# A change to a kernel

A Trainium2 kernel in raw Bass. Each change is traced through the code before it is run; then its result is given, and at the end why.

## The inputs

The reference program's inputs, by name, type and shape:

~~~text
x: float32 [4, 512, 512]
ctx_2048: float32 [4, 512, 512]
mask_BxS2_bk0: bool [4, 512]
L0_attn_in_proj_w: float32 [2320, 512]
L0_attn_out_proj_w: float32 [512, 1024]
L0_attn_D: float32 [16]
L0_attn_dt_bias: float32 [16]
L0_attn_A_log: float32 [16]
L0_attn_bnorm_w: float32 [128]
L0_attn_cnorm_w: float32 [128]
L0_attn_ln_w: float32 [512]
L0_attn_ln_b: float32 [512]
L0_ffn_W_r: float32 [512, 1]
L0_ffn_b_r: float32 [1]
L0_ffn_W1: float32 [512, 2048]
L0_ffn_b1: float32 [2048]
L0_ffn_W2: float32 [2048, 512]
L0_ffn_b2: float32 [512]
L0_ffn_position_ids: int32 [4, 1024]
L0_ffn_cache_position: int32 [1024]
L1_attn_weight_qkv: float32 [768, 512]
L1_attn_weight_proj: float32 [512, 512]
L1_ffn_w1: float32 [1408, 512]
L1_ffn_w2: float32 [512, 1408]
L1_ffn_w3: float32 [1408, 512]
~~~

## The kernel

This version passes the check below. Parts that the changes do not touch are left out, as marked.

~~~python
from contextlib import ExitStack
import numpy as np
import concourse.bass as bass
from concourse import mybir
F32 = mybir.dt.float32
F32R = mybir.dt.float32r
BF16 = mybir.dt.bfloat16
F8 = mybir.dt.float8e4
U32 = mybir.dt.uint32
U8 = mybir.dt.uint8
ALU = mybir.AluOpType
ACT = mybir.ActivationFunctionType
AX = mybir.AxisListType
SIZE = {F32: 4, F32R: 4, BF16: 2, U8: 1, F8: 1}
P = 128
BATCH, SEQ, D = 4, 512, 512
NT = BATCH * SEQ // P
TPB = SEQ // P
KD = D // P
EPS = 1e-5
DI, DS, NH, HD = 1024, 128, 16, 64
DPROJ = 2 * DI + 2 * DS + NH
HG = 4
NG = NH // HG
# ... lines 25 to 28 left out
AH, AKV, AHD = 16, 4, 32
# ... lines 30 to 36 left out
ABS, QUARTERS = 8, 4
MAGIC = 1.5 * 2.0 ** 23
FP8_MAX = 448.0
HANDED_ON = {"squared": ("bc_squared", NT), "d_mean": ("bc_turned", NT), "e_mean": ("bcT_ready", NT),
             "f_mean": ("pair_done", NT), "e_centred": ("cb_ready", NT), "e_back": ("xs_ready", 2 * NT), "f_centred": ("sums_done", NT),
# ... lines 42 to 48 stand in the diff
    def __init__(self, engine, sig):
        self.engine, self.sig, self.seen = engine, sig, {}
    def wait_ge(self, name, count):
        if self.seen.get(name, 0) < count:
            self.engine.wait_ge(self.sig(name), count + HANDED_ON.get(name, (name, 0))[1])
            self.seen[name] = count
# ... lines 55 to 60 left out
class Banks:
    def __init__(self, banks, held):
        self.banks, self.held, self.now = banks, held, 0.0
        self.free = dict.fromkeys(range(len(banks)), 0.0)
        self.of, self.let_go = {}, {}
    def claim(self, w, key, name, count):
        at = min(self.free, key=self.free.get)
        if at in self.let_go:
            w.wait_ge(*self.let_go[at])
        self.let_go[at] = (name, count)
        self.of[key] = self.banks[at]
        long, after = self.held[key[0]]
        self.now += long
        self.free[at] = self.now + after
        return self.banks[at]
    def use(self, some):
        self.free = dict.fromkeys(some, self.now)
class Region:
    def __init__(self, nc, start, end):
        self.nc, self.at, self.end = nc, start, end
    def room(self, shape, dt):
        size = SIZE[dt]
        for extent in shape[1:]:
            size *= extent
        return -(-size // 32) * 32
    def one(self, name, shape, dt=F32):
        at, self.at = self.at, self.at + self.room(shape, dt)
        assert self.at <= self.end, (name, self.at, self.end)
        return self.nc.alloc_sbuf_tensor_at(name, list(shape), dt, offset=at)
    def ring(self, name, count, shape, dt=F32):
        return [self.one(f"{name}_{n}", shape, dt) for n in range(count)]
def decoder_kernel(nc, x_in, ctx_in, ctxT_in, mask_in, win_in, wout_in, d_in, dtb_in, alog_in, bw_in, cw_in,
                   lnw_in, lnb_in, wr_in, br_in, w1_in, b1_in, w2_in, b2_in, wqkv_in, wproj_in,
                   f1_in, f2_in, f3_in, out):
    with ExitStack() as top:
        signals = {}
        def sig(name):
            name = HANDED_ON.get(name, (name, 0))[0]
            if name not in signals:
                signals[name] = top.enter_context(nc.semaphore(name))
# ... lines 101 to 107 stand in the diff
            "e": (3.5, 2), "g": (0.8, 2), "h": (0.8, 3), "down": (2.4, 2)})
# ... lines 109 to 115 stand in the diff
        win_hi, win_lo = (ph.one(n, [P, KD, DPROJ], F32R) for n in ("win_hi", "win_lo"))
        win_end = ph.at
        wout_hi, wout_lo = (ph.one(n, [P, DI // P, D], F32R) for n in ("wout_hi", "wout_lo"))
# ... lines 119 to 140 stand in the diff
        y = ph.ring("y", 2, [P, DI])
        land_at.append(ph.at)
        yT_hi, yT_lo = ph.one("yT_hi", [P, DI], F32R), ph.one("yT_lo", [P, DI], F32R)
        off = ph.one("off", [P, 512])
        state = ph.one("state", [P, DI])
        land = [Region(nc, at, top_end).one(f"land_{n}", [P, KD * 512]) for n, at in enumerate(land_at)]
# ... lines 147 to 152 left out
        rounds = [lands[:n].count(lands[n]) for n in range(NP)]
# ... lines 154 to 159 stand in the diff
            return ap[:, a:b].unsqueeze(2).broadcast_to([P, b - a, HD])
# ... lines 161 to 169 left out
        route = rt.ring("route", BATCH, [P, 8, TPB])
# ... lines 171 to 184 left out
        fs, abs_sum = rt.one("fs", [P, 12]), rt.one("abs_sum", [P, 8])
# ... lines 186 to 190 left out
        ph = Region(nc, rt.at, qtmp_start)
# ... lines 192 to 195 left out
        before = ph.one("before", [P, P])
# ... lines 197 to 208 left out
        ph = Region(nc, rt.at, qtmp_start)
# ... lines 210 to 234 left out
        def spread(name, number, shape, dt=F32, parts=work):
            made = []
            for k in range(number):
                part = next(p for p in parts if p.end - p.at >= Region.room(p, shape, dt) or p is parts[-1])
# ... lines 239 to 248 left out
        at = spread("at", 1, [P, 3, BATCH * AH])[0]
# ... lines 250 to 274 left out
        PRODS, PVS, ADDS = [0], [0], [0]
# ... lines 276 to 291 left out
        def tensor_program(e):
            w = Waits(e, sig)
            def product(bank, pairs, start=True, stop=True):
                for n, (a, b) in enumerate(pairs):
                    made = e.matmul(bank, a, b, start=start and n == 0, stop=stop and n == len(pairs) - 1)
                return made
            def thrice(a_hi, a_lo, b_hi, b_lo):
                return [(a_hi, b_hi), (a_hi, b_lo), (a_lo, b_hi)]
            def turn(bank, src, n, idn):
                for k in range(n):
                    made = e.transpose(bank[:, k * P:(k + 1) * P], src[:, k * P:(k + 1) * P], idn[:])
                return made
            def turn_un(i):
# ... lines 305 to 307 left out
                turn(bank, un, KD, ident).then_inc(sig("u_turned"), 1)
            def project(i, n):
# ... lines 310 to 312 left out
                bank = banks.claim(w, (("proj0", "proj_x", "proj_x", "proj_z", "proj_z")[n], i, n), *let_go)
# ... lines 314 to 316 left out
                product(bank[:, 0:b - a], [pair for k in range(KD) for pair in thrice(
                    hi[:, k, :], lo[:, k, :], win_hi[:, k, a:b], win_lo[:, k, a:b])]).then_inc(sig("projected"), 1)
# ... lines 319 to 333 stand in the diff
                e.matmul(bank[:, 0:P], cb[:], cT[:], start=True, stop=True).then_inc(sig("pair_done"), 1)
# ... lines 335 to 348 stand in the diff
                oi, _ = order_of(m)
                bank = banks.claim(w, ("off", m, n), "off_scaled", 2 * oi + n + 1)
                w.wait_ge("bcT_ready", m + 1)
                w.wait_ge("state_ready", 2 * oi + 2)
                e.matmul(bank[:], cT[:], state[:, n * 512:(n + 1) * 512], start=True, stop=True).then_inc(
                    sig("off_done"), 1)
            def y_product(m, n):
                bank = banks.claim(w, ("y", m, n), "y_added", 2 * m + n + 1)
                w.wait_ge("xs_ready", 2 * m + 2)
                for j in range(NH // 2):
                    h = n * NH // 2 + j
                    w.wait_ge("w_ready", NG * m + h // HG + 1)
                    made = e.matmul(bank[:, j * HD:(j + 1) * HD], wgt[h // HG][:, h % HG, :],
                                    xs[m % 2][:, h * HD:(h + 1) * HD], start=True, stop=True)
                made.then_inc(sig("y_done"), 1)
            def state_product(m):
                if m % TPB == TPB - 1:
                    return
                _, si = order_of(m)
# ... lines 368 to 374 stand in the diff
                w.wait_ge("y_gated", 2 * k + n + 1)
                turn(bank, y[k % 2][:, n * 512:(n + 1) * 512], 4, ident).then_inc(sig("y_turned"), 1)
            def mix_out(k):
                bank = banks.claim(w, ("out", k), "x_mixed", k + 1)
# ... lines 379 to 386 left out
            project(0, 2)
# ... lines 388 to 393 stand in the diff
                if new:
                    project(i, 0)
                if mix:
                    turn_bc(m)
                    sums(m)
# ... lines 399 to 415 left out
                if mix:
                    y_product(m, 0)
                if new:
                    project(i, 3)
# ... lines 420 to 425 stand in the diff
                    y_product(m, 1)
                if old:
                    mix_out(k)
                if mix:
                    state_product(m)
            def turn_u(i):
                bank = banks.claim(w, ("u", i), "uT_hi", NT + i + 1)
                w.wait_ge("u_ready", NT + i + 1)
                turn(bank, b_u[i % 2], KD, ident).then_inc(sig("u_turned"), 1)
# ... lines 435 to 469 left out
            def spread_weights(n):
# ... lines 471 to 474 left out
                w.wait_ge("weighed", b + 1)
# ... lines 476 to 479 left out
            def positions(n):
# ... lines 481 to 483 left out
                bank = banks.claim(w, ("pos", b), "route_step", 7 * b + 6)
# ... lines 485 to 491 stand in the diff
                if c < TPB - 1:
                    return
                bank = banks.claim(w, ("rows", b), "gathered_lo", b + 1)
                w.wait_ge("picked", b + 1)
# ... lines 496 to 529 left out
            def ffn_up(f):
# ... lines 531 to 538 left out
                product(bank[:], pairs).then_inc(sig("up_done"), 1)
            def ffn_down(f):
                w.wait_ge("hT_lo", f + 1)
                w.wait_ge("half_lo_1", f + 1)
                for b in range(BATCH):
                    slots = slice(b * SLOTS, (b + 1) * SLOTS)
                    made = product(accs[b][:], thrice(hT_hi[f % 2][:, slots], hT_lo[f % 2][:, slots],
                                                      half_hi[1][f % 2][:], half_lo[1][f % 2][:]),
                                   start=f == 0, stop=f == KF - 1)
                made.then_inc(sig("down_done"), 1)
# ... lines 549 to 555 stand in the diff
                    ternary_total((0, 6, 13).index(f))
# ... lines 557 to 642 left out
        def vector_program(e):
            w, own = Waits(e, sig), Steps()
            def a_stats(g):
                b, first, end = groups[g]
# ... lines 647 to 672 left out
            def low_uT(i):
                w.wait_ge("uT_hi", i + 1)
                e.tensor_tensor(a_uT_lo[i % 2][:].rearrange("p k n -> p (k n)"), un[:],
                                a_uT_hi[i % 2][:].bitcast(F32).rearrange("p k n -> p (k n)"),
                                ALU.subtract).then_inc(sig("uT_lo"), 1)
            def low_piece(n):
                w.wait_ge("win_hi", n + 1)
                hi, lo, _, _ = todo[n]
                e.tensor_tensor(lo, piece_view(n), hi.bitcast(F32), ALU.subtract).then_inc(sig("win_lo"), 1)
            def dt_raw(i):
                bank = banks.of["proj0", i, 0]
# ... lines 684 to 701 stand in the diff
                bank = banks.of["bcT", m]
                w.wait_ge("bc_turned", m + 1)
# ... lines 704 to 707 left out
                e.tensor_copy(cb[:], bank[:, 0:P])
# ... lines 709 to 735 stand in the diff
                oi, _ = order_of(m)
                half = NH // 2
# ... lines 738 to 741 left out
                e.tensor_tensor(by_head(off[:]), by_head(banks.of["off", m, n][:]),
                                heads(ex[m % 2][:, 0, :], n * half, (n + 1) * half), ALU.mult).then_inc(
                    sig("off_scaled"), 1)
            def gate_y(m, n):
# ... lines 746 to 751 left out
                part = y[m % 2][:, cols]
# ... lines 753 to 755 left out
                e.tensor_tensor(part, part, zs[m % 2][:, cols], ALU.mult).then_inc(sig("y_gated"), 1)
            def gate_z(i, n):
                part = zs[i % 2][:, n * 512:(n + 1) * 512]
# ... lines 759 to 770 left out
            def add_state(m):
# ... lines 772 to 775 left out
                for n in range(2):
                    bank, part = banks.of["state", m, n], state[:, n * 512:(n + 1) * 512]
# ... lines 778 to 808 left out
# ... lines 809 to 821 stand in the diff
                if i + 1 < NT:
                    normal(i + 1)
                if mix:
                    turned_bc(m)
                if new:
                    dt_raw(i)
# ... lines 828 to 840 stand in the diff
                    low_yT(k, 0)
                if mix:
# ... lines 843 to 845 left out
                if mix:
                    weigh_pair(m, 2)
                    gate_y(m, 0)
                if new:
# ... lines 850 to 855 stand in the diff
                    gate_z(i, 1)
                if i == 1:
# ... lines 858 to 868 stand in the diff
                    add_mixed(k)
                if mix:
# ... lines 871 to 925 left out
                e.tensor_scalar(wc, wc, br[:], None, ALU.add).then_inc(sig("weighed"), 1)
# ... lines 927 to 972 left out
                e.tensor_tensor(gathered_lo[:, :, slots], banks.of["rows", b][:].rearrange("p (k s) -> p k s", k=KD),
                                gathered_hi[:, :, slots].bitcast(F32), ALU.subtract).then_inc(sig("gathered_lo"), 1)
# ... lines 975 to 1001 left out
                e.tensor_scalar(inv, inv, FP8_MAX, None, ALU.mult).then_inc(sig("scale_step"), 1)
            def memory_magic(b, n):
                part = wq[:, b].rearrange("p k n -> p (k n)")[:, n * 2 * SEQ:(n + 1) * 2 * SEQ]
# ... lines 1005 to 1288 left out
        def scalar_program(e):
            w = Waits(e, sig)
            def high_piece(n):
                w.wait_ge(f"land_{lands[n]}", 16 * (rounds[n] + 1))
                e.activation(todo[n][0], piece_view(n), ACT.Copy).then_inc(sig("win_hi"), 1)
            def scale_x(i):
# ... lines 1295 to 1297 left out
                e.activation(x[i][:], x[i][:], ACT.Identity, bias=a_rs[b % 2][:, 4, c:c + 1],
                             scale=a_rs[b % 2][:, 3, c:c + 1]).then_inc(sig("x_scaled"), 1)
            def high_uT(i):
# ... lines 1301 to 1303 left out
                e.activation(a_uT_hi[i % 2][:].rearrange("p k n -> p (k n)"), un[:], ACT.Copy).then_inc(sig("uT_hi"), 1)
# ... lines 1305 to 1321 stand in the diff
                w.wait_ge("dt_log", 3 * i + 2)
                e.activation(lg, lg, ACT.Ln, bias=1.0).then_inc(sig("dt_log"), 1)
            def keep_xs(i, n):
# ... lines 1325 to 1329 left out
                e.activation(xs[i % 2][:, n * 512:(n + 1) * 512], banks.of["proj_x", i, 1 + n][:], ACT.Copy).then_inc(
                    sig("xs_ready"), 1)
            def tanh_z(i, n):
                w.wait_ge("projected", 5 * i + 4 + n)
                if i >= 2:
                    w.wait_ge("y_gated", 2 * (i - 2) + 2)
                e.activation(zs[i % 2][:, n * 512:(n + 1) * 512], banks.of["proj_z", i, 3 + n][:], ACT.Tanh,
                             scale=0.5).then_inc(sig("z_tanh"), 1)
            def exp_sums(m):
                w.wait_ge("sums_done", m + 1)
                if m >= 2:
                    w.wait_ge("state_decayed", decay_count(m - 2))
                    w.wait_ge("off_scaled", 2 * off_count(m - 2))
# ... lines 1343 to 1348 stand in the diff
                    w.wait_ge("y_done", 2 * (m - 1) + q // 2 + 1)
                else:
                    w.wait_ge("win_lo", 5)
                w.wait_ge("decay_summed", G + 1)
                e.activation(wgt[q][:].rearrange("p a b -> p (a b)"), banks.of["decay", G][:], ACT.Exp).then_inc(
                    sig("decay_exp"), 1)
            def high_yT(k, n):
                w.wait_ge("y_turned", 2 * k + n + 1)
# ... lines 1357 to 1369 left out
            e.activation(nega[:], nega[:], ACT.Exp).then_inc(sig("nega_exp"), 1)
# ... lines 1371 to 1375 left out
            scale_x(0)
# ... lines 1377 to 1382 stand in the diff
                if mix:
# ... lines 1384 to 1404 left out
                if mix:
                    exp_decay(m, 2)
                if new:
# ... lines 1408 to 1416 stand in the diff
                if i >= 2:
                    w.wait_ge(f"{name}_rstd", 3 * (i - 2) + 1)
                w.wait_ge("squared", squared[0])
                e.activation(b_squares[:], x[i][:], ACT.Square, bias=mv[:, 1:2], accum_out=mv[:, 2:3]).then_inc(
# ... lines 1421 to 1434 left out
            def normal_v(i):
# ... lines 1436 to 1439 left out
                e.activation(u3[b % 2][:, c, :], x[i][:], ACT.Identity, bias=route[b][:, 0, c:c + 1],
                             scale=route[b][:, 1, c:c + 1]).then_inc(sig("v_ready"), 1)
# ... lines 1442 to 1537 left out
            def keep_x(i):
                b, c = divmod(i, TPB)
                w.wait_ge("kept_ready", 4 * b + 4)
                e.activation(x[i][:], x[i][:], ACT.Identity, bias=route[b][:, 0, c:c + 1],
                             scale=route[b][:, 1, c:c + 1]).then_inc(sig("x_kept"), 1)
# ... lines 1543 to 1584 left out
            def silu(n, p):
# ... lines 1586 to 1591 left out
                e.activation(f_h[n % 2][:, a:b], banks.of["g", n, p][:, 0:b - a], ACT.Silu,
                             scale=fm[n % 12][:, 4:5]).then_inc(sig("g_ready"), 1)
# ... lines 1594 to 1683 left out
        def gpsimd_program(e):
            w = Waits(e, sig)
            def diagonal(ap, start, op, pattern, slope, fill, name, n):
                e.memset(ap, start).then_inc(sig(name), 1)
                w.wait_ge(name, n + 1)
                e.affine_select(out=ap, in_=ap, compare_op=op, fill=fill, base=0, pattern=[[pattern, P]],
                                channel_multiplier=slope).then_inc(sig(name), 1)
            def stats(g):
                b, first, end = groups[g]
                r1, r2, rr, gain, shift, tmp = (a_rs[b % 2][:, n, first:end] for n in range(6))
                mean, var = a_mv[b % 2][:, first:end, 0], a_mv[b % 2][:, first:end, 1]
                half, n = mhalf[:, 0:end - first], 10 * g
# ... lines 1696 to 1709 left out
                e.tensor_tensor(r2, r2, half, ALU.pow).then_inc(sig("stat_step"), 1)
                w.wait_ge("stat_step", n + 6)
                e.tensor_tensor(rr, r1, r2, ALU.mult).then_inc(sig("stat_step"), 1)
                e.tensor_scalar(gain, r1, 1.0, 1.0, ALU.add, ALU.mult).then_inc(sig("stat_step"), 1)
# ... lines 1714 to 1716 left out
            def root_bc(i):
                s = sq[i % 2]
                w.wait_ge("bc_squared", i + 1)
                e.tensor_scalar(s[:, 0:2], s[:, 0:2], 1.0 / DS, EPS, ALU.mult, ALU.add).then_inc(sig("bc_rms"), 1)
# ... lines 1721 to 1753 stand in the diff
                    w.wait_ge("y_turned", 2 * (m - 2) + 2)
                else:
                    w.wait_ge("win_lo", 6)
                e.tensor_tensor(by_head(y[m % 2][:]), by_head(xs[m % 2][:]), heads(dvec, 0, NH), ALU.mult).then_inc(
                    sig("y_skip"), 1)
            def add_off(m, n):
# ... lines 1760 to 1765 left out
                e.tensor_tensor(y[m % 2][:, cols], y[m % 2][:, cols], off[:], ALU.add).then_inc(sig("y_off"), 1)
            def weigh_xs(m):
# ... lines 1768 to 1772 left out
                e.tensor_tensor(by_head(xs[m % 2][:]), by_head(xs[m % 2][:]), heads(ex[m % 2][:, 1, :], 0, NH),
                                ALU.mult).then_inc(sig("xs_weighted"), 1)
            diagonal(ident[:], 0.0, ALU.not_equal, -1, 1, 1.0, "consts", 0)
            e.memset(ones[:], 1.0).then_inc(sig("consts"), 1)
# ... lines 1777 to 1797 stand in the diff
                if i + 2 < NT and (i + 2) % TPB == 0:
                    stats((i + 2) // TPB + 1)
                if mix:
                    add_off(m, 0)
# ... lines 1802 to 1810 stand in the diff
                    w.wait_ge(f"{name}_rstd", 3 * i - 3)
                e.tensor_scalar(mv[:, 1:2], total, -1.0, 1.0 / D, ALU.mult, ALU.mult).then_inc(sig(f"{name}_mean"), 1)
            def row_deviation(i, name, mv, scale, shift, read):
# ... lines 1814 to 1816 left out
                e.tensor_scalar(scale, mv[:, 2:3], 1.0 / D, EPS, ALU.mult, ALU.add).then_inc(sig(f"{name}_rstd"), 1)
                w.wait_ge(f"{name}_rstd", 3 * i + 1)
                e.tensor_tensor(scale, scale, mhalf[:, 0:1], ALU.pow).then_inc(sig(f"{name}_rstd"), 1)
                w.wait_ge(f"{name}_rstd", 3 * i + 2)
                e.tensor_scalar(shift, mv[:, 1:2], scale, 1.0, ALU.mult, ALU.mult).then_inc(sig(f"{name}_rstd"), 1)
# ... lines 1822 to 1831 left out
            def keep_factors(n):
# ... lines 1833 to 1835 left out
                shift, scale, sel, acc = (route[b][:, k, :] for k in (0, 1, 4, 5))
# ... lines 1837 to 1854 left out
            def by_block(b, n, scale):
                part = wq[:, b].rearrange("p k n -> p (k n)")[:, n * 2 * SEQ:(n + 1) * 2 * SEQ]
                return part.rearrange("p (g n) -> p g n", n=P), bscale[:, b, scale, n * 2 * KD:(n + 1) * 2 * KD] \
                    .unsqueeze(2).broadcast_to([P, 2 * KD, P])
            def scale_up(b, n):
                view, scale = by_block(b, n, 2)
                w.wait_ge("scale_step", 3 * b + 3)
                w.wait_ge("scored", TPB * b + TPB)
                e.tensor_tensor(view, view, scale, ALU.mult).then_inc(sig("q_step"), 1)
# ... lines 1864 to 1867 left out
                e.tensor_tensor(half_memory(b, n), half_memory(b, n), qtmp[:], ALU.add).then_inc(sig("q_step"), 1)
# ... lines 1869 to 1872 left out
            def scale_down(b, n):
                view, scale = by_block(b, n, 3)
                w.wait_ge("q_step", 4 * (2 * b + n) + 3)
                e.tensor_tensor(view, view, scale, ALU.mult).then_inc(sig("q_step"), 1)
# ... lines 1877 to 1933 left out
            def attend_part(n, t):
                if t > n % BATCH:
                    return
                turn = PVS[n] + t - 1
# ... lines 1938 to 2173 left out
~~~

## The check

Each version is built for the chip and then run in the instruction-level simulator with its race detector on. The run must end, and the outputs must be finite and agree with the reference within bounds. A version can fail by a data race, a semaphore race, a deadlock, NaN or inf, wrong values, a read of memory that it has not written, or a refusal by the build. The simulator fills memory that was never written with NaN and refuses most reads of bytes that still belong to an earlier tile. The race detector takes semaphore waits and drains, with what follows from them, as order. Queue order serves between TensorE's matmuls and transposes, except in the row-tile case below; on another engine it does not order a compute instruction's write after an earlier compute instruction's read, whatever the distance. It also counts as data races, when nothing orders them, two engines on one PSUM bank and 32-partition quadrant, reads included; two matmuls from different row tiles of one tiling mode into one bank and quadrant; and two Pool instructions in which different Q7 cores both read or both write the same 16 partitions, the cores being counted from each operand's start partition. A wait on an engine's compute instruction covers its earlier compute instructions. Most reads of SBUF or PSUM bytes last written under another tensor's name are refused, padding included.

## Change 1, to the kernel above

~~~diff
--- before.py
+++ after.py
@@ -42,7 +42,9 @@
              "f_scale": ("ex_ready", NT), "f_rounded": ("y_skip", NT), "h_scale": ("x_scaled", NT),
              "oT_lo": ("z_ready", 2 * NT), "wproj_hi": ("yT_hi", 2 * NT), "wproj_lo": ("yT_lo", 2 * NT),
              "h_rounded": ("out_done", NT), "h_gain": ("bc_scaled", NT), "v_ready": ("y_done", 2 * NT),
-             "q_step": ("y_gated", 2 * NT), "u_mean": ("y_turned", 2 * NT), "v_mean": ("y_added", 2 * NT)}
+             "q_step": ("y_gated", 2 * NT), "u_mean": ("y_turned", 2 * NT), "v_mean": ("y_added", 2 * NT),
+             "tops_made": ("z_tanh", 2 * NT), "limits_made": ("dt_log", 3 * NT), "limits_turned": ("bc_rms", 2 * NT),
+             "scale_step": ("cum_done", NT), "weighed": ("cum_hi", NT), "picked": ("cum_lo", NT)}
 def behind(n, lags):
     return [n - lag if 0 <= n - lag < NT else None for lag in range(lags)]
 class Waits:
@@ -101,7 +103,7 @@
             return signals[name]
         banks = Banks([top.enter_context(nc.psum_tensor(f"bank{i}", [P, 512], F32)) for i in range(8)], {
             "un": (0.5, 4.5), "proj0": (1.5, 7), "proj_x": (2.8, 2), "proj_z": (2.8, 3), "bcT": (0.3, 2.5),
-            "sums": (0.6, 2), "pair": (0.3, 2), "decay": (0.6, 2.5), "off": (0.9, 3), "y": (1.8, 3), "state": (0.9, 3),
+            "sums": (0.6, 2), "cum": (0.2, 2), "pair": (0.3, 2), "decay": (0.6, 2.5), "off": (0.9, 3), "y": (1.8, 3), "state": (0.9, 3),
             "yT": (0.5, 7.5), "out": (5.5, 2), "u": (0.5, 2.5), "scores": (3.5, 3), "p": (0.5, 2), "read": (3.5, 3),
             "row": (0.6, 2), "pos": (0.5, 2), "rows": (5, 3), "place": (0.5, 2), "acc": (0, 0), "up": (2.8, 2),
             "scatter": (0.9, 2), "du": (0.5, 3), "qkv": (2.1, 2), "o": (0.5, 2), "attended": (3.5, 2), "eu": (0.5, 2), "limits": (0.3, 12), "total": (0.3, 5),
@@ -109,7 +111,7 @@
         top_end = nc.sbuf_usable_end // 32 * 32
         fixed = Region(nc, -(-nc.sbuf_base // 32) * 32, top_end)
         x = fixed.ring("x", NT, [P, D])
-        ident, ones = fixed.one("ident", [P, P]), fixed.one("ones", [P, P])
+        ident, ones = fixed.one("ident", [P, P]), fixed.one("ones", [P, 1])
         mhalf = fixed.one("mhalf", [P, 8])
         b_sum = fixed.one("b_sum", [P, NT])
         ph = Region(nc, fixed.at, top_end)
@@ -119,22 +121,25 @@
         lnw, lnb = ph.one("lnw", [P, KD]), ph.one("lnb", [P, KD])
         bw, cw, bcw = (ph.one(n, [P, 1]) for n in ("bw", "cw", "bcw"))
         dvec, dtb, nega = (ph.one(n, [P, NH]) for n in ("dvec", "dtb", "nega"))
+        upto_start = ph.at
         upto, beyond = ph.one("upto", [P, P]), ph.one("beyond", [P, P])
-        beyond_r = ph.one("beyond_r", [P, P], F32R)
+        upto_r = Region(nc, upto_start, ph.at).one("upto_r", [P, P], F32R)
+        eye_h, band, signs = ph.one("eye_h", [P, NH // 2]), ph.one("band", [P, 2 * DS // NH]), ph.one("signs", [P, 2])
         a_st = ph.one("a_st", [P, TPB, 6])
         a_mv = ph.ring("a_mv", 2, [P, TPB, 2])
         a_rs = ph.ring("a_rs", 2, [P, 6, TPB])
         un = ph.one("un", [P, D])
         a_uT_hi, a_uT_lo = (ph.ring(n, 2, [P, KD, P], F32R) for n in ("a_uT_hi", "a_uT_lo"))
-        bc = ph.ring("bc", 2, [P, 2 * DS])
+        bs, cs = ph.ring("bs", 2, [P, DS]), ph.one("cs", [P, DS])
         sq = ph.ring("sq", 2, [P, 4])
-        dt = ph.ring("dt", 2, [P, 4, NH])
-        dth = ph.ring("dth", 2, [P, NH], F32R)
+        dt = ph.ring("dt", 2, [P, 3, NH])
+        cum = ph.one("cum", [P, P], F32R)
+        cum_s = ph.ring("cum_s", 2, [P, P], F32R)
         cb, cT = ph.one("cb", [P, P]), ph.one("cT", [P, P])
         xs, zs = ph.ring("xs", 2, [P, DI]), ph.ring("zs", 2, [P, DI])
         ex = ph.ring("ex", 2, [P, 3, NH])
         land_at = [ph.at]
-        da_hi, da_lo = (ph.ring(n, 4, [P, HG // 2, P], F32R) for n in ("da_hi", "da_lo"))
+        cum_h = ph.ring("cum_h", NG, [P, HG, P], F32R)
         land_at.append(ph.at)
         wgt = ph.ring("wgt", NG, [P, HG, P])
         land_at.append(ph.at)
@@ -154,6 +159,13 @@
         groups = [(0, 0, 1), (0, 1, TPB)] + [(b, 0, TPB) for b in range(1, BATCH)]
         def group_of(i):
             return min(i, 1) if i < TPB else i // TPB + 1
+        far_rows, head_rows = (slice(P // 2, P // 2 + 3), slice(0, 3)), (slice(0, P // 2), slice(P // 2, P))
+        def decay_rows(q):
+            return slice(0, P if q // 2 else P // 2 + 3)
+        def by_half(ap):
+            return ap.rearrange("p (g v k s h) -> p s g v k h", g=2, v=2, k=2, s=2)
+        def bc_half(i, n):
+            return cs if n else bs[i % 2]
         def piece_view(n):
             return land[lands[n]][:, 0:KD * todo[n][3]].rearrange("p (k n) -> p k n", k=KD)
         def heads(ap, a, b):
@@ -319,15 +331,24 @@
             def turn_bc(m):
                 bank = banks.claim(w, ("bcT", m), "bcT_ready", m + 1)
                 w.wait_ge("bc_scaled", m + 1)
-                turn(bank, bc[m % 2], 2, ident).then_inc(sig("bc_turned"), 1)
+                for n in range(2):
+                    made = e.transpose(bank[:, n * P:(n + 1) * P], bc_half(m, n)[:], ident[:])
+                made.then_inc(sig("bc_turned"), 1)
             def sums(m):
                 bank = banks.claim(w, ("sums", m), "ex_ready", m + 1)
                 w.wait_ge("consts", 8)
-                w.wait_ge("dt_step", 6 * m + 6)
-                da = dt[m % 2][:, 2, :]
-                e.matmul(bank[:, 0:NH], upto[:], da, start=True, stop=True)
-                e.matmul(bank[:, NH:2 * NH], beyond[:], da, start=True, stop=True)
-                e.matmul(bank[:, 2 * NH:3 * NH], ones[:], da, start=True, stop=True).then_inc(sig("sums_done"), 1)
+                w.wait_ge("mixer_consts", 1)
+                w.wait_ge("dt_step", 7 * m + 4)
+                logs = dt[m % 2][:, 2, :]
+                e.matmul(bank[:, 0:NH], upto_r[:].bitcast(F32), logs, start=True, stop=True)
+                e.matmul(bank[:, NH:2 * NH], beyond[:], logs, start=True, stop=True)
+                e.matmul(bank[:, 2 * NH:3 * NH], ones[:].broadcast_to([P, P]), logs, start=True, stop=True).then_inc(
+                    sig("sums_done"), 1)
+            def running(i):
+                bank = banks.claim(w, ("cum", i), "cum_lo", i + 1)
+                w.wait_ge("mixer_consts", 1)
+                w.wait_ge("dt_step", 7 * i + 7)
+                e.matmul(bank[:, 0:P], cum[:], upto_r[:], start=True, stop=True).then_inc(sig("cum_done"), 1)
             def pair(m):
                 bank = banks.claim(w, ("pair", m), "cb_ready", m + 1)
                 w.wait_ge("bcT_ready", m + 1)
@@ -335,14 +356,12 @@
             def decay(m, q):
                 G = NG * m + q
                 bank = banks.claim(w, ("decay", G), "decay_exp", G + 1)
-                w.wait_ge("mixer_consts", 1)
-                w.wait_ge("da_hi", G + 1)
-                w.wait_ge("da_lo", G + 1)
-                for k in range(2):
-                    n = (2 * G + k) % 4
-                    made = product(bank[:, k * 2 * P:(k + 1) * 2 * P],
-                                   [(beyond_r[:], half[n][:].rearrange("p a b -> p (a b)")) for half in (da_hi, da_lo)])
-                made.then_inc(sig("decay_summed"), 1)
+                w.wait_ge("far_rows", 17)
+                w.wait_ge("cum_shaped", m + 1)
+                w.wait_ge("cum_spread", G + 1)
+                rows = decay_rows(q)
+                e.matmul(bank[:], cum_s[q // 2][rows, :], cum_h[q][rows].rearrange("p a b -> p (a b)"), start=True,
+                         stop=True).then_inc(sig("decay_summed"), 1)
             def off_product(m, n):
                 if m % TPB == 0:
                     return
@@ -368,7 +387,7 @@
                 for n in range(2):
                     bank = banks.claim(w, ("state", m, n), "state_ready", 2 * si + n + 1)
                     w.wait_ge("xs_weighted", si + 1)
-                    e.matmul(bank[:], bc[m % 2][:, 0:DS], xs[m % 2][:, n * 512:(n + 1) * 512],
+                    e.matmul(bank[:], bs[m % 2][:], xs[m % 2][:, n * 512:(n + 1) * 512],
                              start=True, stop=True).then_inc(sig("state_done"), 1)
             def turn_y(k, n):
                 bank = banks.claim(w, ("yT", k, n), "yT_lo", 2 * k + n + 1)
@@ -388,6 +407,7 @@
             project(0, 3)
             turn_un(1)
             project(0, 4)
+            running(0)
             for i in range(1, NT + 2):
                 m, k = i - 1, i - 2
                 new, mix, old = i < NT, m < NT, 0 <= k
@@ -420,6 +440,7 @@
                 if mix:
                     decay(m, 3)
                 if new:
+                    running(i)
                     project(i, 4)
                 if mix:
                     off_product(m, 1)
@@ -485,7 +506,7 @@
                 w.wait_ge("consts", 10)
                 w.wait_ge("route_step", 7 * b + 5)
                 e.matmul(bank[:, 0:TPB], before[:], route[b][:, 4, :], start=True, stop=False)
-                e.matmul(bank[:, 0:TPB], ones[:], route[b][:, 5, :], start=False, stop=True).then_inc(
+                e.matmul(bank[:, 0:TPB], ones[:].broadcast_to([P, P]), route[b][:, 5, :], start=False, stop=True).then_inc(
                     sig("route_turn"), 1)
             def gather(n):
                 b, c = divmod(n, TPB)
@@ -549,7 +570,7 @@
             def ternary_total(n):
                 bank = banks.claim(w, ("total", n), "total_kept", n + 1)
                 w.wait_ge("abs_summed", ABS * (n + 1))
-                e.matmul(bank[:, 0:ABS], ones[:], abs_sum[:], start=True, stop=True).then_inc(sig("totalled"), 1)
+                e.matmul(bank[:, 0:ABS], ones[:].broadcast_to([P, P]), abs_sum[:], start=True, stop=True).then_inc(sig("totalled"), 1)
             ffn_up(0)
             for f in range(KF):
                 if f in (0, 6, 13):
@@ -684,18 +705,14 @@
                 w.wait_ge("small_loaded", 80)
                 w.wait_ge("bc_squared", i + 1)
                 if i:
-                    w.wait_ge("dt_step", 6 * i)
-                if i >= 2:
-                    w.wait_ge("sums_done", i - 1)
-                    w.wait_ge("da_hi", NG * (i - 1))
-                    w.wait_ge("da_lo", NG * (i - 1))
+                    w.wait_ge("dt_step", 7 * i)
                 e.tensor_tensor(dt[i % 2][:, 0, :], bank[:, 2 * DS:2 * DS + NH], dtb[:], ALU.add).then_inc(
                     sig("dt_step"), 1)
             def scale_bc(i):
                 bank = banks.of["proj0", i, 0]
                 w.wait_ge("bc_rms", 2 * i + 2)
                 for n in range(2):
-                    made = e.tensor_scalar(bc[i % 2][:, n * DS:(n + 1) * DS], bank[:, n * DS:(n + 1) * DS],
+                    made = e.tensor_scalar(bc_half(i, n)[:], bank[:, n * DS:(n + 1) * DS],
                                            sq[i % 2][:, 2 + n:3 + n], None, ALU.mult)
                 made.then_inc(sig("bc_scaled"), 1)
             def turned_bc(m):
@@ -709,27 +726,31 @@
                 w.wait_ge("mixer_consts", 2)
                 e.tensor_scalar(cT[:], bank[:, P:2 * P], bcw[:], None, ALU.mult).then_inc(sig("bcT_ready"), 1)
             def mask_pair(m):
-                w.wait_ge("consts", 6)
+                w.wait_ge("mixer_consts", 1)
                 w.wait_ge("pair_done", m + 1)
-                e.tensor_tensor(cb[:], banks.of["pair", m][:, 0:P], upto[:], ALU.mult).then_inc(sig("cb_ready"), 1)
-            def spread_hi(m, q):
-                G = NG * m + q
-                w.wait_ge("dt_step", 6 * m + 6)
-                if G >= 2:
-                    w.wait_ge("decay_summed", G - 1)
-                for k in range(2):
-                    h = q * HG + k * HG // 2
-                    made = e.tensor_tensor(
-                        da_hi[(2 * G + k) % 4][:], upto[:].unsqueeze(1).broadcast_to([P, HG // 2, P]),
-                        dth[m % 2][:, h:h + HG // 2].bitcast(F32).unsqueeze(2).broadcast_to([P, HG // 2, P]),
-                        ALU.mult)
-                made.then_inc(sig("da_hi"), 1)
+                e.tensor_tensor(cb[:], banks.of["pair", m][:, 0:P], upto_r[:].bitcast(F32), ALU.mult).then_inc(sig("cb_ready"), 1)
+            def low_cum(i):
+                w.wait_ge("cum_hi", i + 1)
+                for first in (P // 4, 3 * P // 4):
+                    rows = slice(first, first + P // 4)
+                    made = e.tensor_tensor(cum[rows, :], banks.of["cum", i][rows, 0:P], cum[rows, :].bitcast(F32),
+                                           ALU.subtract)
+                made.then_inc(sig("cum_lo"), 1)
+            def spread_cum(i, q):
+                rows, first = head_rows[q // 2], q % 2 * HG
+                w.wait_ge("cum_shaped", i + 1)
+                if i:
+                    w.wait_ge("decay_summed", NG * (i - 1) + q + 1)
+                e.tensor_tensor(cum_h[q][rows], cum[rows, :].bitcast(F32).unsqueeze(1).broadcast_to([P // 2, HG, P]),
+                                eye_h[rows, first:first + HG].unsqueeze(2).broadcast_to([P // 2, HG, P]),
+                                ALU.mult).then_inc(sig("cum_spread"), 1)
             def weigh_pair(m, q):
                 G = NG * m + q
                 w.wait_ge("decay_exp", G + 1)
                 w.wait_ge("cb_ready", m + 1)
-                e.tensor_tensor(wgt[q][:], wgt[q][:], cb[:].unsqueeze(1).broadcast_to([P, HG, P]),
-                                ALU.mult).then_inc(sig("w_ready"), 1)
+                e.scalar_tensor_tensor(out=wgt[q][:], in0=wgt[q][:], scalar=1.0,
+                                       in1=cb[:].unsqueeze(1).broadcast_to([P, HG, P]), op0=ALU.min,
+                                       op1=ALU.mult).then_inc(sig("w_ready"), 1)
             def scale_off(m, n):
                 if m % TPB == 0:
                     return
@@ -809,13 +830,20 @@
             low_piece(4)
             low_uT(1)
             w.wait_ge("consts", 8)
-            e.tensor_copy(beyond_r[:], beyond[:]).then_inc(sig("mixer_consts"), 1)
+            e.tensor_copy(upto_r[:], upto[:]).then_inc(sig("mixer_consts"), 1)
             w.wait_ge("small_loaded", 80)
             e.tensor_tensor(bcw[:], bw[:], cw[:], ALU.mult).then_inc(sig("mixer_consts"), 1)
+            e.tensor_reduce(eye_h[:], ident[:].rearrange("p (b h) -> p h b", h=NH // 2), AX.X, ALU.add)
+            e.tensor_reduce(band[:], ident[:].rearrange("p (b h) -> p b h", h=NH // 2), AX.X, ALU.add).then_inc(
+                sig("mixer_consts"), 1)
+            w.wait_ge("mixer_consts", 3)
+            e.tensor_reduce(signs[:], band[:].rearrange("p (b s) -> p s b", s=2), AX.X, ALU.add).then_inc(
+                sig("mixer_consts"), 1)
             gate_z(0, 0)
-            spread_hi(0, 0)
-            spread_hi(0, 1)
             gate_z(0, 1)
+            low_cum(0)
+            for q in range(NG):
+                spread_cum(0, q)
             for i in range(1, NT + 2):
                 m, k = i - 1, i - 2
                 new, mix, old = i < NT, m < NT, 0 <= k
@@ -828,13 +856,11 @@
                     scale_bc(i)
                 if mix:
                     mask_pair(m)
-                    spread_hi(m, 2)
                 if i + 1 < NT:
                     scale_un(i + 1)
                 if mix:
                     weigh_pair(m, 0)
                     weigh_pair(m, 1)
-                    spread_hi(m, 3)
                 if i == 1:
                     low_piece(5)
                 if old:
@@ -850,6 +876,8 @@
                     gate_z(i, 0)
                 if mix:
                     weigh_pair(m, 3)
+                if new:
+                    low_cum(i)
                 if old:
                     low_yT(k, 1)
                 if new:
@@ -858,11 +886,15 @@
                     low_piece(6)
                 if mix:
                     scale_off(m, 1)
+                if new:
+                    spread_cum(i, 0)
+                    spread_cum(i, 1)
+                if mix:
                     gate_y(m, 1)
                     decay_state(m)
                 if new:
-                    spread_hi(i, 0)
-                    spread_hi(i, 1)
+                    spread_cum(i, 2)
+                    spread_cum(i, 3)
                 if i + 3 < NT and (i + 3) % TPB == 0:
                     a_stats((i + 3) // TPB + 1)
                 if old:
@@ -1305,17 +1337,17 @@
             def square_bc(i):
                 bank = banks.of["proj0", i, 0]
                 w.wait_ge("projected", 5 * i + 1)
+                if i:
+                    w.wait_ge("bc_turned", i)
                 if i >= 2:
-                    w.wait_ge("bc_scaled", i - 1)
-                    w.wait_ge("bc_turned", i - 1)
                     w.wait_ge("state_done", 2 * state_count(i - 2))
                 for n in range(2):
-                    made = e.activation(bc[i % 2][:, n * DS:(n + 1) * DS], bank[:, n * DS:(n + 1) * DS], ACT.Square,
+                    made = e.activation(bc_half(i, n)[:], bank[:, n * DS:(n + 1) * DS], ACT.Square,
                                         accum_out=sq[i % 2][:, n:n + 1])
                 made.then_inc(sig("bc_squared"), 1)
             def log_dt(i):
                 raw, lg = dt[i % 2][:, 0, :], dt[i % 2][:, 1, :]
-                w.wait_ge("dt_step", 6 * i + 1)
+                w.wait_ge("dt_step", 7 * i + 1)
                 e.activation(lg, raw, ACT.Abs).then_inc(sig("dt_log"), 1)
                 w.wait_ge("dt_log", 3 * i + 1)
                 e.activation(lg, lg, ACT.Exp, scale=-1.0).then_inc(sig("dt_log"), 1)
@@ -1343,6 +1375,20 @@
                     w.wait_ge("xs_weighted", state_count(m - 2))
                 e.activation(ex[m % 2][:].rearrange("p a h -> p (a h)"), banks.of["sums", m][:, 0:3 * NH],
                              ACT.Exp).then_inc(sig("ex_ready"), 1)
+            def high_cum(i):
+                w.wait_ge("cum_done", i + 1)
+                e.activation(cum[:], banks.of["cum", i][:, 0:P], ACT.Copy).then_inc(sig("cum_hi"), 1)
+            def shape_cum(i):
+                w.wait_ge("mixer_consts", 4)
+                w.wait_ge("far_rows", 17)
+                w.wait_ge("cum_lo", i + 1)
+                if i:
+                    w.wait_ge("decay_summed", NG * i)
+                for g, rows in enumerate(head_rows):
+                    e.activation(cum_s[g][rows, :], cum[rows, :].bitcast(F32), ACT.Identity, bias=signs[rows, 0:1],
+                                 scale=signs[rows, 1:2])
+                e.activation(cum[:], cum[:].bitcast(F32), ACT.Identity, bias=signs[:, 1:2],
+                             scale=signs[:, 0:1]).then_inc(sig("cum_shaped"), 1)
             def exp_decay(m, q):
                 G = NG * m + q
                 if m:
@@ -1377,6 +1423,8 @@
             tanh_z(0, 0)
             tanh_z(0, 1)
             scale_x(1)
+            high_cum(0)
+            shape_cum(0)
             for i in range(1, NT + 2):
                 m, k = i - 1, i - 2
                 new, mix, old = i < NT, m < NT, 0 <= k
@@ -1408,9 +1456,12 @@
                     tanh_z(i, 0)
                 if mix:
                     exp_decay(m, 3)
+                if new:
+                    high_cum(i)
                 if old:
                     high_yT(k, 1)
                 if new:
+                    shape_cum(i)
                     tanh_z(i, 1)
             def square_rows(i, name, mv):
                 w.wait_ge(f"{name}_mean", i + 1)
@@ -1721,33 +1772,56 @@
                 w.wait_ge("bc_rms", 2 * i + 1)
                 e.tensor_tensor(s[:, 2:4], s[:, 0:2], mhalf[:, 0:2], ALU.pow).then_inc(sig("bc_rms"), 1)
             def decay_logs(i):
-                raw, lg, da, low = (dt[i % 2][:, n, :] for n in range(4))
+                raw, lg, logs = (dt[i % 2][:, n, :] for n in range(3))
+                plus, minus = (by_half(cum[:])[:, n] for n in range(2))
+                twice = logs.rearrange("p (g h) -> p g h", g=2).unsqueeze(2).broadcast_to([P, 2, 2, NH // 2])
                 w.wait_ge("dt_log", 3 * i + 3)
+                if i:
+                    w.wait_ge("cum_spread", NG * i)
                 if i >= 2:
                     w.wait_ge("sums_done", i - 1)
-                    w.wait_ge("da_hi", NG * (i - 1))
-                e.tensor_scalar(da, raw, 0.0, -1.0, ALU.max, ALU.mult).then_inc(sig("dt_step"), 1)
-                w.wait_ge("dt_step", 6 * i + 2)
-                e.tensor_tensor(da, da, lg, ALU.subtract).then_inc(sig("dt_step"), 1)
+                e.tensor_scalar(logs, raw, 0.0, -1.0, ALU.max, ALU.mult).then_inc(sig("dt_step"), 1)
+                w.wait_ge("dt_step", 7 * i + 2)
+                e.tensor_tensor(logs, logs, lg, ALU.subtract).then_inc(sig("dt_step"), 1)
                 w.wait_ge("nega_exp", 1)
-                w.wait_ge("dt_step", 6 * i + 3)
-                e.tensor_tensor(da, da, nega[:], ALU.mult).then_inc(sig("dt_step"), 1)
-                w.wait_ge("dt_step", 6 * i + 4)
-                e.tensor_copy(dth[i % 2][:], da).then_inc(sig("dt_step"), 1)
-                w.wait_ge("dt_step", 6 * i + 5)
-                e.tensor_tensor(low, da, dth[i % 2][:].bitcast(F32), ALU.subtract).then_inc(sig("dt_step"), 1)
-            def spread_lo(m, q):
-                G = NG * m + q
+                w.wait_ge("dt_step", 7 * i + 3)
+                e.tensor_tensor(logs, logs, nega[:], ALU.mult).then_inc(sig("dt_step"), 1)
+                w.wait_ge("dt_step", 7 * i + 4)
+                e.tensor_copy(plus[:, :, :, 0, :], twice).then_inc(sig("dt_step"), 1)
+                w.wait_ge("dt_step", 7 * i + 5)
+                e.tensor_tensor(plus[:, :, :, 1, :], twice, plus[:, :, :, 0, :].bitcast(F32), ALU.subtract).then_inc(
+                    sig("dt_step"), 1)
+                w.wait_ge("dt_step", 7 * i + 6)
+                both = cum[:].rearrange("p (a s h) -> p s a h", s=2, h=NH // 2)
+                e.tensor_scalar(both[:, 1], both[:, 0].bitcast(F32), -1.0, 1.0, ALU.mult, ALU.mult).then_inc(
+                    sig("dt_step"), 1)
+            def hide_before():
+                n = 0
+                w.wait_ge("consts", 8)
+                for g, rows in enumerate(far_rows):
+                    for part, start, fill in ((off[rows, 0:P], 1.0, 0.0), (off[rows, P:2 * P], 0.0, -2.0 ** 100)):
+                        e.memset(part, start).then_inc(sig("far_rows"), 1)
+                        w.wait_ge("far_rows", n + 1)
+                        e.affine_select(out=part, in_=part, compare_op=ALU.is_ge, fill=fill, base=-(P // 4),
+                                        pattern=[[1, P]], channel_multiplier=-(P // 4)).then_inc(sig("far_rows"), 1)
+                        w.wait_ge("far_rows", n + 2)
+                        n += 2
+                e.memset(cum_s[1][0:P // 2].bitcast(F32), 0.0).then_inc(sig("far_rows"), 1)
+                w.wait_ge("far_rows", 9)
+                for g, rows in enumerate(far_rows):
+                    e.tensor_copy(cum_s[g][rows, :], off[rows, 0:P]).then_inc(sig("far_rows"), 1)
+                    w.wait_ge("far_rows", 10 + g)
+            def hide_columns():
                 w.wait_ge("win_lo", 1)
-                w.wait_ge("dt_step", 6 * m + 6)
-                if G >= 2:
-                    w.wait_ge("decay_summed", G - 1)
-                for k in range(2):
-                    h = q * HG + k * HG // 2
-                    made = e.tensor_tensor(
-                        da_lo[(2 * G + k) % 4][:], upto[:].unsqueeze(1).broadcast_to([P, HG // 2, P]),
-                        dt[m % 2][:, 3, h:h + HG // 2].unsqueeze(2).broadcast_to([P, HG // 2, P]), ALU.mult)
-                made.then_inc(sig("da_lo"), 1)
+                w.wait_ge("dt_step", 7)
+                for n, q in enumerate((2, 3)):
+                    e.memset(cum_h[q][0:P // 2].bitcast(F32), 0.0).then_inc(sig("far_rows"), 1)
+                    w.wait_ge("far_rows", 12 + n)
+                for q in range(NG):
+                    rows = far_rows[q // 2]
+                    e.tensor_copy(cum_h[q][rows], off[rows, P:2 * P].unsqueeze(1).broadcast_to([3, HG, P])).then_inc(
+                        sig("far_rows"), 1)
+                    w.wait_ge("far_rows", 14 + q)
             def skip_y(m):
                 w.wait_ge("xs_ready", 2 * m + 2)
                 if m >= 2:
@@ -1777,21 +1851,18 @@
             e.memset(mhalf[:], -0.5).then_inc(sig("consts"), 1)
             diagonal(upto[:], 1.0, ALU.is_ge, 1, -1, 0.0, "consts", 4)
             diagonal(beyond[:], 1.0, ALU.is_gt, -1, 1, 0.0, "consts", 6)
-            w.wait_ge("consts", 8)
+            hide_before()
             stats(0)
             stats(1)
             root_bc(0)
             decay_logs(0)
-            spread_lo(0, 0)
-            spread_lo(0, 1)
+            hide_columns()
             for i in range(1, NT + 2):
                 m = i - 1
                 new, mix = i < NT, m < NT
                 if new:
                     root_bc(i)
                 if mix:
-                    spread_lo(m, 2)
-                    spread_lo(m, 3)
                     skip_y(m)
                 if new:
                     decay_logs(i)
@@ -1802,9 +1873,6 @@
                     add_off(m, 1)
                 if mix:
                     weigh_xs(m)
-                if new:
-                    spread_lo(i, 0)
-                    spread_lo(i, 1)
             def row_mean(i, name, summed, total, mv):
                 w.wait_ge(summed, i + 1)
                 if i >= 2:
~~~

### Trace

1. The diff in order.
 - `HANDED_ON` gains six names.
 - `Banks` gains a "cum" hold.
 - `ones` shrinks to [P, 1].
 - `upto_r` is laid over `upto`; `eye_h`, `band` and `signs` are new.
 - `bc` becomes `bs` and `cs`; `dth`, `da_hi` and `da_lo` give way to `cum`, `cum_s` and `cum_h`.
 - Row helpers are added.
 - TensorE: `turn_bc`, `sums`, `running`, `decay`, the state operand, and broadcasts of `ones`.
 - VectorE: `dt_raw`, `scale_bc`, `mask_pair`, `low_cum`, `spread_cum`, `weigh_pair`, and the constants by `tensor_reduce`.
 - ScalarE: `square_bc`, `high_cum`, `shape_cum`.
 - Pool: `decay_logs` with six steps, `hide_before`, `hide_columns`; `spread_lo` is removed.

2. Semaphore offsets. Do the old names end at the added constants? `z_tanh` rises twice per tile, giving 2·NT = 32. `dt_log` gives 3·NT = 48 and `bc_rms` gives 32. `cum_done`, `cum_hi` and `cum_lo` rise once for i = 0 and once for each i of 1..15, so 16 each. The constants match. The later phase's increments are partly in left-out lines, so their exact ordering is not visible.

3. `dt_step`. Tile 0: `dt_raw` makes 1, then Pool makes 2, 3, 4 (clamp, subtract, times nega), 5 (copy of high), 6 (low) and 7 (negation). The waits 7i+2 through 7i+6 stand before the matching steps, `sums` waits for 7m+4, and `running` waits for 7i+7. For i = 8 the base is 56 and `dt_raw` waits for 56. For i = 15 the last value is 112. The counts close.

4. `cum` columns. `by_half` gives column 64g + 32v + 16k + 8s + h, with h of extent 8. `plus[:, :, :, 0, :]` is [P, 2, 2, 8], the same as `twice`. k = 0 receives the rounded value, k = 1 the remainder. `both` negates s = 0 into s = 1 over a = 8. All 128 columns are written before `running(0)` reads them, so there is no unwritten read.

5. `cum` reuse. Tensor reads it and raises `cum_done`; `high_cum` waits and overwrites it; `low_cum` waits for `cum_hi` and rewrites partitions 32–63 and 96–127; `shape_cum` waits for `cum_lo`; `spread_cum` waits for `cum_shaped`. For i = 1, Pool's `decay_logs` waits for `cum_spread` 4, which is all four spreads of tile 0. For i = 8 it waits for 32. The chain of one `cum` buffer is closed by these waits.

6. `cum_s` and `cum_h` reuse. `shape_cum(1)` waits for `decay_summed` 4, all decays of m = 0. `spread_cum(1, q)` waits for q+1. In the tensor loop `decay(m, 3)` comes before `running(i)`, so neither wait requires something behind it. A cycle was suspected between `high_cum(i)` and `exp_decay(m, 3)`; the exponential is earlier on ScalarE and needs only `decay(m, 3)`, so no cycle appears.

7. `far_rows`. `hide_before` makes four memset and select pairs (8), one memset (9) and two copies (11). `hide_columns` makes two memsets (13) and four copies (17). The waits for 17 can be met. For q below 2 the contraction uses partitions 0–66: 64 live rows and three mask rows. For q of 2 or 3 it uses all 128, with 0–63 zeroed and 0–2 then refilled. Every row read is written.

8. `upto_r` over `upto`. The in-place copy reads `upto` after `consts` 8 and writes under `upto_r`; later readers (`sums`, `running`, `mask_pair`) use `upto_r` and wait for `mixer_consts` 1. `beyond` sits in the next 512 bytes per partition and is untouched. This closes.

9. `bs` and `cs`. The single `cs` is rewritten by `square_bc(i)` after `bc_turned` i. At i = 1 that is the transpose of tile 0. `bs[i % 2]` also keeps the `state_done` wait. This closes.

10. The constants. For `eye_h`, `ident` [128, 128] is viewed by "p (b h) -> p h b" with h = NH // 2 = 8, so b = 16. The input is [128, 8, 16], reduction over X leaves [128, 8], and `eye_h` is allocated [P, 8]. That fits, and eye_h[p, h] is 1 where p % 8 = h.

11. `band` is allocated as `[P, 2 * DS // NH]` = [128, 16]. Its instruction is `e.tensor_reduce(band[:], ident[:].rearrange("p (b h) -> p h b", h=NH // 2), AX.X, ALU.add)`. The input is again [128, 8, 16]; X is the innermost axis, of extent 16. The result has 8 values per partition while `band[:]` names 16. Could the names be read otherwise? With h = 8 fixed, b must be 16 and the view puts b last, so no.

12. Does the consumer explain the 16 columns? `signs` reads `band[:].rearrange("p (b s) -> p s b", s=2)`, [128, 2, 8], to give [128, 2]. `shape_cum` needs signs[p, s] = 1 where (p // 8) % 2 = s, since the s field of step 4 has stride 8. That needs band[p, b] marking p // 8 = b, a sum over h with 16 results. The printed view sums over b and marks p % 8 instead. Both the extent and the content are wrong.

13. What follows. An output of 16 elements for a reduction that yields 8 is an operand mismatch visible from static shapes, before any run. The Trainium skill's page on DVE write accounting says that writing fewer elements than the destination pattern promises hangs the engine, so the form is illegal for the hardware too. Were it accepted with only 8 columns written, `signs` would read columns 8–15 unwritten; with some other filling, the signs would follow p's parity and the values would be wrong.

14. Remaining places. `scalar_tensor_tensor` on `wgt` and `cb` uses SBUF operands both starting at partition 0. `low_cum` reads PSUM and SBUF at the same start partition, 32 or 96. `ones[:].broadcast_to([P, P])` is a step of 0 on the free side of a read. Nothing here precedes step 11.

15. Forecast. The `band` reduction is certain on every schedule and is met while instructions are being constructed, ahead of any simulated effect. A refusal over the mismatched operand shapes is the expected first failure; a read of unwritten columns, wrong signs or a hang are the alternatives if the shapes went unchecked.

Verdict before the run: the build refuses it (chance of passing: 3 in 100).

### Result

The version failed with a data race.

~~~text
RaceCondition: Single-core race (core 0)
WRITE(cum_104) without proper synchronization with prior op READ(cum_104) which is Activation instruction #21, but this WRITE is only synchronized with Activation instructions through #20.
Prior Instruction I-8883 : ACT Activation wait:S[cum_lo]>=1 out=[dt.float32r@cum_s_0_105_set:[[128, 64], [1, 128]]] in=[dt.float32@cum_104_set:[[128, 64], [1, 128]], dt.float32@signs_86_set:[[2, 64], [1, 1]], dt.float32@signs_86_set+1:[[2, 64], [1, 1]], 0] func=ActivationFunctionType.Identity 
Current Instruction I-8885 : ACT Activation out=[dt.float32r@cum_104_set:[[128, 128], [1, 128]]] in=[dt.float32@cum_104_set:[[128, 128], [1, 128]], dt.float32@signs_86_set+1:[[2, 128], [1, 1]], dt.float32@signs_86_set:[[2, 128], [1, 1]], 0] func=ActivationFunctionType.Identity  update:S[cum_shaped]++1
~~~

## Trying a fix

In `shape_cum(0)` ScalarE instruction #21, I-8883, reads `cum[0:64]` to fill `cum_s_0`. I-8885, the last activation of the function, then overwrites all 128 partitions of `cum`. The loop's activations carry no increment and no wait follows them, so I-8885 is ordered only through #20, and queue order does not protect the earlier reads. The in-place rewrite added by the change set this off. A repair has to make the rewrite wait for both reads in the loop. An increment on the loop's second activation, #22, and a ScalarE wait before the rewrite cover both, since a wait on an engine's compute instruction covers its earlier compute instructions. Delaying a consumer such as `spread_cum` would not separate the two.

~~~diff
--- before.py
+++ after.py
@@ -1386,6 +1386,8 @@
                     w.wait_ge("decay_summed", NG * i)
                 for g, rows in enumerate(head_rows):
-                    e.activation(cum_s[g][rows, :], cum[rows, :].bitcast(F32), ACT.Identity, bias=signs[rows, 0:1],
-                                 scale=signs[rows, 1:2])
+                    made = e.activation(cum_s[g][rows, :], cum[rows, :].bitcast(F32), ACT.Identity, bias=signs[rows, 0:1],
+                                        scale=signs[rows, 1:2])
+                made.then_inc(sig("cum_copied"), 1)
+                w.wait_ge("cum_copied", i + 1)
                 e.activation(cum[:], cum[:].bitcast(F32), ACT.Identity, bias=signs[:, 1:2],
                              scale=signs[:, 0:1]).then_inc(sig("cum_shaped"), 1)
~~~

`cum_copied` rises once per tile, and the wait for i + 1 puts both reads before the rewrite, so the race closes without a circular wait. One semaphore name is added; the change drops two names, adds six and hands six on, so it should fit. The main risk is a fault hidden behind the first tile, in the left-out bank claims or in the handed-on counts of the later phases. Chance of passing: 72 in 100.

The patched version passed the check.

The run confirms that both loop reads are now ordered before the rewrite and that no later fault was hidden, in the simulator's check only, as the patched version was not run on a chip. The patch adds one increment and one wait per tile, and no wait beyond the one that the two reads need. It gives up any overlap of either read with the rewrite, and takes one more semaphore. The forecast's risk in bank claims and later phases rested on left-out lines and did not appear.

## Why change 1 failed

The deciding rule is the check's: outside TensorE, queue order does not order a compute instruction's write after an earlier compute instruction's read, whatever the distance. Before the change no ScalarE instruction rewrote such an operand here: `da_hi` and `da_lo` were made from `dth` and `dt` by VectorE and Pool, and `decay` read them directly.

Chip harm is unclear. The Trainium skill's PSUM page calls ScalarE's queue strict FIFO, but its ScalarE page says back-to-back ACTIVATEs overlap. Whether the rewrite can reach bytes that the earlier activation has still to read was not tried on a chip.

The trace in hindsight. Step 5 went wrong. It followed `cum` between engines ("`shape_cum` waits for `cum_lo`; `spread_cum` waits for `cum_shaped`") and treated `shape_cum` as one action. Listing the reads and writes of its three instructions, with the check's rule on queue order, would have shown the race before the run.

Steps 11, 12, 13 and 15 made the `band` reduction a fault and its refusal the expected first failure. Step 11 misquotes the line: its view is `"p (b h) -> p b h"`, which leaves X as h, of extent 8, and gives 16 sums that mark p // 8, just what step 12 asks for. The failing version was built and reached the race detector, and the patched version leaves that reduction unchanged and passes with right values.

Step 13 also stretched the skill page on DVE write accounting. That page concerns a uOp program's writes against its destination pattern, and here the two counts agree.

To carry over. When one engine other than TensorE reads a buffer and later rewrites it, list each instruction's reads and writes and find the semaphore wait or drain, direct or through another engine, that puts the last read before the write. If an increment is added for that wait to a semaphore already in use, recount every consumer of it. Copy a view's axes from the code before counting its results.
